# A change to a kernel

A Trainium2 kernel in raw Bass. Each change is traced through the code before it is run; then its result is given, and at the end why.

## The inputs

From the reference program:

~~~python
kernel_name = 'mk_conv_seq_d2_conv_nchw512_r2_9a7dbc'
~~~

The reference program's inputs, by name, type and shape:

~~~text
x: float32 [8, 256, 32, 32]
L0_conv_gamma: float32 [1, 256, 1, 1]
L0_conv_w_qkv: float32 [768, 256]
L0_conv_w_out: float32 [256, 256]
L0_conv_cpb_w0: float32 [64, 2]
L0_conv_cpb_b0: float32 [64]
L0_conv_cpb_w1: float32 [64, 64]
L0_conv_cpb_b1: float32 [64]
L0_conv_cpb_w2: float32 [8, 64]
L0_conv_cpb_b2: float32 [8]
L1_conv_Wf: float32 [32, 256]
L1_conv_bf: float32 [32]
L1_conv_Wg: float32 [32, 256]
L1_conv_bg: float32 [32]
L1_conv_Wh: float32 [256, 256]
L1_conv_bh: float32 [256]
L1_conv_gamma: float32 [1]
~~~

## The kernel

This version passes the check below. Parts that the changes do not touch are left out, as marked.

~~~python
from contextlib import ExitStack
import numpy as np
import concourse.bass as bass
from concourse import mybir
ALU = mybir.AluOpType
ACT = mybir.ActivationFunctionType
AX_X = mybir.AxisListType.X
F32 = mybir.dt.float32
F32R = mybir.dt.float32r
P = 128
HD = 32
HG = P // HD
# ... lines 13 to 15 left out
BIASED = 3
HP = HG // 2
P_SLOTS = 5
PV_LAG = 2
def two_layer_attention(nc, x, gamma, w_qkv, w_out, w0, b0, w1, b1, w2, b2,
                        Wf, bf, Wg, bg, Wh, bh, gamma1, rel_log, ident_in, out):
    B, C, H, W = x.shape
    N = H * W
    KC = C // P
    NT = N // P
    HALF = 512
    NHALF = N // HALF
    G = C // P
    ROWS = P // W
    DY, DX = 2 * H - 1, 2 * W - 1
# ... lines 31 to 34 left out
    KS = 3 * HD
    TG = NHALF * NT
    x_dram = x.rearrange("b (k p) h w -> b p k (h w)", p=P)
    out_dram = out.rearrange("b (k p) h w -> b p k (h w)", p=P)
    table_dram = nc.dram_tensor("bias_table", [G * HG, DY * DX], F32)
    q_dram = nc.dram_tensor("q_parts", [2, HG, HD, N], F32)
    k_dram = nc.dram_tensor("k_parts", [2, HG, HD, N], F32)
    lines_dram = nc.dram_tensor("bias_lines", [W, G * HG, DY, W], F32)
    with ExitStack() as ctx:
        def sb(name, shape, dt=F32):
            return ctx.enter_context(nc.sbuf_tensor(name, shape, dt))
        def sem(name):
            return ctx.enter_context(nc.semaphore(name))
        psum = ctx.enter_context(nc.psum_tensor("psum", [P, 8, HALF], F32))
        def pair(bank):
            return psum[:, bank:bank + 2, :].rearrange("p a b -> p (a b)")
        ident = sb("ident", [P, P])
# ... lines 52 to 56 left out
        wfgT = sb("wfgT", [P, KC, 2, KS])
        bfg = sb("bfg", [KS, 2])
        bh_all = sb("bh_all", [P, C])
        gamma_col = sb("gamma_col", [P, KC])
        gamma1_col = sb("gamma1_col", [P, 1])
# ... lines 62 to 68 stand in the diff
        rowsum = sb("rowsum", [P, HG * NT])
        lnsum = sb("lnsum", [P, HG * NT])
# ... lines 71 to 78 stand in the diff
        x1 = sb("x1", [P, KC, N])
        fg_stack = sb("fg_stack", [KS, 2, N], F32R)
# ... lines 81 to 85 left out
        rstd = o[:, 1, :]
# ... lines 87 to 120 left out
        def counted(name, per_batch):
            s = sem(name)
            credit[name] = (s, per_batch)
# ... lines 124 to 144 stand in the diff
        lines_loaded = sem("lines_loaded")
        per_batch = {name: k for name, (s, k) in credit.items()}
        SEMS = {name: s for name, (s, k) in credit.items()}
        def need(eng, name, b, n):
            value = b * per_batch[name] + (per_batch[name] + n)
            if isinstance(value, int):
                if value > 0:
                    eng.wait_ge(SEMS[name], value)
            elif eng is nc.sync:
                need_beside(eng, (lines_stored, 16 * W), (name, b, n))
            else:
                eng.wait_ge(SEMS[name], value)
        def need_beside(eng, constant, *waits):
            values = [(name, b * per_batch[name] + (per_batch[name] + n)) for name, b, n in waits]
            values = [(name, v if isinstance(v, int) else eng.to_reg(v)) for name, v in values]
            eng.wait_ge(*constant)
# ... lines 161 to 167 stand in the diff
        side_0 += [(8 + t, "v", t) for t in range(NT)] + [(7 + t, "keep_v", t) for t in range(NT)]
        side_0 += [(14 + i, "proj", i) for i in range(KC * NHALF * G)]
# ... lines 170 to 177 stand in the diff
        for t in range(NT):
# ... lines 179 to 192 stand in the diff
                        yield kind, arg, b - 1
                elif kind in AHEAD or (kind in QK and g == 1):
                    if not last:
# ... lines 196 to 220 stand in the diff
        def batches(eng, body):
            body(0, first=True, last=False)
# ... lines 223 to 229 stand in the diff
        def _(sp):
            for name in ("x_loaded", "res_loaded", "q_stored", "q_loaded", "k_stored", "k_loaded", "rows_loaded",
                         "y_stored"):
                sp.sem_inc(SEMS[name], per_batch[name])
            sp.dma_start(xn[:], x_dram[0]).then_inc(x_loaded, 16)
            n = 0
            for dst, src in (
                (ident[:], ident_in),
                (wq_raw, w_qkv.rearrange("(t p) c -> p t c", p=P)),
# ... lines 239 to 263 left out
            for x in range(W):
                src = table_dram.ap().rearrange("h (a w) -> h a w", w=DX)[:, :, W - 1 - x:2 * W - 1 - x]
# ... lines 266 to 271 left out
            def through_dram(dram, store_sem):
                sp.dma_start(dram.ap().rearrange("l h d n -> (h d) l n"), st[:].bitcast(F32)).then_inc(store_sem, 16)
            def q_rows(b, g, stacks_done):
                need(sp, "lo_ready", b, 2 * g + 1)
                need(sp, "q_loaded", b, g * Q_DMAS)
                through_dram(q_dram, q_stored)
# ... lines 278 to 285 stand in the diff
                through_dram(k_dram, k_stored)
            def k_in(b, g, chunk):
                need(sp, "k_stored", b, 16 * (g + 1))
                cols = slice(KCHUNKS[chunk], KCHUNKS[chunk + 1])
# ... lines 290 to 302 stand in the diff
            def result_out(b):
                need(sp, "y_ready", b, KC * NHALF)
                sp.dma_start(out_dram[b], x1[:]).then_inc(y_stored, 16)
            q_rows(0, 0, ("s_mm", -1, SN))
# ... lines 307 to 312 stand in the diff
                if not last:
# ... lines 314 to 333 stand in the diff
            sp.wait_ge(y_stored, 16 * (B + 1))
        @block.tensor
        def _(pe):
            for name in TENSOR:
                pe.sem_inc(SEMS[name], per_batch[name])
            pe.wait_ge(weights_loaded, 16 * N_WEIGHTS)
            pe.wait_ge(consts_set, 1)
            turned = 0
            for src in tiles_to_turn((wq_raw, wo_raw, wh_raw), (wf_raw, wg_raw), (w0_raw, w1_raw, w2_raw)):
                rows, cols = src.shape
                if turned >= 8:
                    pe.wait_ge(w_kept, turned - 7)
                pe.transpose(psum[0:cols, turned % 8, 0:rows], src, ident[0:rows, 0:rows]).then_inc(w_turned, 1)
# ... lines 347 to 361 left out
            def product(quantum, bank, lhsT, src, done, rows=P):
                half, k = divmod(quantum, KC)
                mm = pe.matmul(psum[0:rows, bank + half, :], lhsT(k), src[:, k, half * HALF:(half + 1) * HALF],
                               start=(k == 0), stop=(k == KC - 1))
                if quantum == NHALF * KC - 1:
                    mm.then_inc(SEMS[done], 1)
            def do(kind, arg, b, g, first, last, tail=False):
# ... lines 369 to 394 left out
                elif kind == "proj":
                    j, gg = divmod(arg, G)
                    c, half = divmod(j, NHALF)
# ... lines 398 to 403 left out
                    elif j >= 2 and gg == 0:
                        need(pe, "x1_ready", b, j - 1)
                    mm = pe.matmul(psum[:, 6 + j % 2, :], woutT[:, gg, c * P:(c + 1) * P],
# ... lines 407 to 419 stand in the diff
                    elif last:
                        need(pe, "o_ready", b + 1, NHALF)
                    elif not tail:
                        need(pe, "lo_ready", b + 2, 1)
                    for k in range(KC):
                        mm = pe.matmul(psum[:, 4 + arg % 2, 0:C], x1[:, k, arg * P:(arg + 1) * P], whT[:, k, :],
                                       start=(k == 0), stop=(k == KC - 1))
# ... lines 427 to 434 stand in the diff
                    mm.then_inc(SEMS["s1_mm"], 1)
                elif kind == "sa":
                    t, i = divmod(arg, QUANTA)
                    c, half = divmod(i, NHALF)
# ... lines 439 to 446 left out
                    mm = pe.matmul(psum[:, 4 + 2 * c + half, :], hs[:, t % 2, c * P:(c + 1) * P],
                                   attn1[t % 3][:, half * HALF:(half + 1) * HALF],
# ... lines 449 to 519 stand in the diff
                                need(pe, "y_ready", b - 1, KC * NHALF)
                        need(pe, "probs_ready", b, g * SN + (q - PV_LAG + 1) * HP)
                        for h in range(HG):
                            mm = pe.matmul(psum[h * HD:(h + 1) * HD, 4 + half, :],
# ... lines 524 to 526 left out
                        mm.then_inc(SEMS["pv_mm"], 1)
# ... lines 528 to 536 left out
                do(kind, arg, b, 1, False, False, tail=True)
        @block.scalar
        def _(act):
            nc.scalar.preload_act_table_set("natural_log_exp_and_others")
            for name in SCALAR:
                act.sem_inc(SEMS[name], per_batch[name])
            def do(kind, arg, b, g, first, last, tail=False):
                if kind == "square":
                    need(act, "k_stored", b - 1, 16 * G)
                    for k in range(KC):
                        need(act, "centered", b, k + 1)
                        nc.scalar.activation(squares[:, k, :], xn[:, k, :], ACT.Square).then_inc(SEMS["squared"], 1)
                elif kind == "rstd":
                    need(act, "var_mm", b, 1)
                    need(act, "proj_mm", b - 2, KC * NHALF)
                    nc.scalar.activation(lnvar, pair(4), ACT.Ln, bias=eps_col[:, 0:1]).then_inc(SEMS["rstd_ready"], 1)
                    need(act, "rstd_ready", b, 1)
                    nc.scalar.activation(rstd, lnvar, ACT.Exp, scale=-0.5).then_inc(SEMS["rstd_ready"], 1)
                elif kind == "high_q":
                    need(act, "qk_mm", b, 2 * (1 - g) + 1)
                    need(act, "k_stored", b, 16 * (1 - g))
                    nc.scalar.activation(st[:, 0, ::-1], pair(4), ACT.Copy, scale=SCALE).then_inc(SEMS["hi_ready"], 1)
                elif kind == "high_k":
                    need(act, "qk_mm", b, 2 * (1 - g) + 2)
                    need(act, "q_stored", b, 16 * (2 - g))
                    nc.scalar.activation(st[:, 0, :], pair(6), ACT.Copy).then_inc(SEMS["hi_ready"], 1)
                elif kind == "keep_v":
                    if arg == 0:
# ... lines 565 to 576 stand in the diff
                    need(act, "nmax1_ready", b, t + 1)
                    if t == 0:
                        need(act, "pv_mm", b + 1, 0 if tail else TG)
                    if t >= 3:
                        need(act, "sa_mm", b, t - 2)
                    if t == 2 and not tail and not last:
# ... lines 583 to 588 stand in the diff
                for g in range(G):
                    for m in range(A_TILES):
                        need(act, "a_max", b, g * A_TILES + m + 1)
# ... lines 592 to 609 stand in the diff
                            need(act, "pv_mm", b, g * TG + (n - P_SLOTS) // HP + 1)
                        elif n == 0:
                            need(act, "pv_mm", b, g * TG)
                            need(act, "sa_mm", b - 2 + g, NT)
# ... lines 614 to 627 stand in the diff
        @block.vector
        def _(dve):
            for name in VECTOR:
                dve.sem_inc(SEMS[name], per_batch[name])
            nc.vector.memset(mean_w[:], 1.0 / C)
            nc.vector.memset(k_stack[KS:KS + 2].bitcast(F32), 1.0)
            nc.vector.memset(eps_col[:], EPS).then_inc(consts_set, 1)
            dve.wait_ge(weights_loaded, 16 * N_WEIGHTS)
# ... lines 636 to 670 left out
            def do(kind, arg, b, g, first, tail=False):
# ... lines 672 to 680 left out
                        nc.vector.tensor_tensor(xn[:, k, :], xn[:, k, :], rstd, ALU.mult).then_inc(SEMS["normed"], 1)
# ... lines 682 to 685 left out
                elif kind == "low_k":
                    need(dve, "hi_ready", b, 2 * (1 - g) + 2)
                    nc.vector.tensor_tensor(st[:, 1, :], pair(6), st[:, 0, :].bitcast(F32),
                                            ALU.subtract).then_inc(SEMS["lo_ready"], 1)
                elif kind == "add_x":
                    c, half = divmod(arg, NHALF)
                    cols = slice(half * HALF, (half + 1) * HALF)
# ... lines 693 to 695 left out
                    nc.vector.tensor_tensor(x1[:, c, cols], x1[:, c, cols], psum[:, 6 + arg % 2, :],
# ... lines 697 to 708 stand in the diff
                    need(dve, "h_mm", b, arg + 1)
                    nc.vector.tensor_tensor(hT[:, arg, :], psum[:, 4 + arg % 2, 0:C], bh_all[:],
                                            ALU.add).then_inc(SEMS["h_ready"], 1)
                elif kind == "max1":
                    bank = 2 * (arg % 2) if tail else bank_of(g, first, ("s1", arg))
# ... lines 714 to 725 left out
                elif kind == "add_y":
                    need(dve, "sa_mm", b, NT)
                    for c in range(KC):
                        for half in range(NHALF):
                            cols = slice(half * HALF, (half + 1) * HALF)
                            nc.vector.scalar_tensor_tensor(x1[:, c, cols], psum[:, 4 + 2 * c + half, :],
                                                           gamma1_col[:, 0:1], x1[:, c, cols], ALU.mult,
                                                           ALU.add).then_inc(SEMS["y_ready"], 1)
            for kind in ("centre", "norm", "low_q", "low_k"):
                do(kind, 0, 0, 1, True)
# ... lines 736 to 783 stand in the diff
N_WEIGHTS = 16 + 6
def back(ap, start, count, total):
    first = total - 1 - start
    stop = first - count
    return ap[:, first:(stop if stop >= 0 else None):-1]
# ... lines 789 to 806 left out
def kernel(**inputs):
# ... lines 808 to 813 left out
    for name, a in named:
        arrays[f"in_{name}_dram"] = a
        args.append(nc.dram_tensor(f"in_{name}_dram", a.shape, mybir.dt.from_np(a.dtype), kind="ExternalInput").ap())
    for i, (shape, dtype) in enumerate(_OUTS):
        args.append(nc.dram_tensor(f"out_{i}_dram", shape, mybir.dt.from_np(np.dtype(dtype)),
# ... lines 819 to 822 left out
~~~

## The check

Each version is built for the chip and then run in the instruction-level simulator with its race detector on. The run must end, and the outputs must be finite and agree with the reference within bounds. A version can fail by a data race, a semaphore race, a deadlock, NaN or inf, wrong values, a read of memory that it has not written, or a refusal by the build. The simulator fills memory that was never written with NaN and refuses most reads of bytes that still belong to an earlier tile.

## Change 1, to the kernel above

~~~diff
--- before.py
+++ after.py
@@ -62,7 +62,7 @@
         bias_lines = sb("bias_lines_sb", [P, G * HG, NA * W])
         xn = sb("xn", [P, KC, N])
         st = sb("st", [P, 2, N], F32R)
-        q_stack = sb("q_stack", [KS + 2, G, HG, N], F32R)
+        q_stack = sb("q_stack", [KS + 2, G, NHALF, HG, HALF], F32R)
         k_stack = sb("k_stack", [KS + 2, HG, N], F32R)
         vT = sb("vT", [P, NT, C])
         nmax = sb("nmax", [P, HG * NT])
@@ -71,8 +71,8 @@
         invsum = sb("invsum", [P, HG * NT])
         shift = sb("shift", [P, 3, HG * NT])
         shift_hi = sb("shift_hi", [P, HG * NT], F32R)
-        shift_parts = sb("shift_parts", [P, 2, HG * NT])
-        shift_rows = sb("shift_rows", [2 * HG * NT, P], F32R)
+        shift_parts = sb("shift_parts", [P, NHALF, 2, HG * NT // NHALF])
+        shift_rows = sb("shift_rows", [HG * NT, NHALF, P], F32R)
         biased = sb("biased", [P, BIASED, N])
         probs = sb("probs", [P, P_SLOTS, 2, HALF])
         o = sb("o", [P, G, N])
@@ -124,21 +124,22 @@
             return s
         x_loaded = counted("x_loaded", 16)
         res_loaded = counted("res_loaded", 16)
-        Q_DMAS = 3 * 16
+        Q_DMAS = 3 * NHALF * 16
         K_DMAS = 2 * 3 * 16
         q_stored = counted("q_stored", G * 16)
         q_loaded = counted("q_loaded", G * Q_DMAS)
         k_stored = counted("k_stored", G * 16)
         k_loaded = counted("k_loaded", G * K_DMAS)
-        rows_loaded = counted("rows_loaded", G * 32)
+        rows_loaded = counted("rows_loaded", G * NHALF * 32)
         y_stored = counted("y_stored", 16)
-        TENSOR = dict(mean_mm=1, var_mm=1, qk_mm=2 * G, v_mm=NT, a_mm=G * HG * NT, shift_mm=G, s_mm=G * TG * HP,
-                      pv_mm=G * TG, proj_mm=KC * NHALF, fg_mm=2, h_mm=NT, s1_mm=NT, sa_mm=NT)
-        VECTOR = dict(centered=KC, normed=KC, lo_ready=2 * G, a_max=G * HG * NT, scaled=G, shifted=2 * G, split_hi=G,
-                      parts_ready=G, bias_added=G * TG * HP, x1_ready=KC * NHALF, fg_lo=2, h_ready=NT,
+        TENSOR = dict(mean_mm=1, var_mm=1, qk_mm=2 * G, v_mm=NT, a_mm=G * HG * NT, shift_mm=G * NHALF, s_mm=G * TG * HP,
+                      pv_mm=G * TG, proj_mm=KC * NHALF, fg_mm=3, h_mm=NT, s1_mm=NT, sa_mm=NT)
+        VECTOR = dict(centered=KC, normed=KC, lo_ready=2 * G, a_max=G * HG * NT, scaled=G * NHALF,
+                      shifted=2 * G * NHALF, split_hi=G * NHALF,
+                      parts_ready=G * NHALF, bias_added=G * TG * HP, x1_ready=KC * NHALF, fg_lo=3, h_ready=NT,
                       nmax1_ready=NT, rl1_ready=NT, hs_ready=NT, y_ready=KC * NHALF)
-        SCALAR = dict(squared=KC, rstd_ready=2, hi_ready=2 * G, v_ready=NT, sum_ready=G * HG * NT, ln_ready=2 * G,
-                      rows_ready=G, probs_ready=G * TG * HP, o_ready=G * NHALF, fg_hi=2, e1_ready=NT)
+        SCALAR = dict(squared=KC, rstd_ready=2, hi_ready=2 * G, v_ready=NT, sum_ready=G * HG * NT, ln_ready=2 * G * NHALF,
+                      rows_ready=G * NHALF, probs_ready=G * TG * HP, o_ready=G * NHALF, fg_hi=3, e1_ready=NT)
         for kind in (TENSOR, VECTOR, SCALAR):
             for name, n in kind.items():
                 counted(name, n)
@@ -161,7 +162,7 @@
             for name, v in values:
                 eng.wait_ge(SEMS[name], v)
         A_TILES = HG * NT
-        TAIL = A_TILES
+        HM = A_TILES // NHALF
         QUANTA = 4
         side_0 = [(i, "q", i) for i in range(QUANTA)] + [(3, "high_q", 0), (5, "low_q", 0)]
         side_0 += [(4 + i, "k", i) for i in range(QUANTA)] + [(9, "high_k", 0), (11, "low_k", 0)]
@@ -170,8 +171,7 @@
         side_0 += [(15 + 2 * j, "add_x", j) for j in range(KC * NHALF)]
         side_0 += [(20 + i, "mean", i) for i in range(QUANTA)] + [(23, "centre", 0), (24, "square", 0)]
         side_0 += [(24 + i, "f", i) for i in range(QUANTA)] + [(27, "high_f", 0), (29, "low_f", 0)]
-        side_0 += [(28 + i, "var", i) for i in range(QUANTA)] + [(31, "rstd", 0), (TAIL, "norm", 0)]
-        side_0 += [(TAIL, "g", i) for i in range(QUANTA)] + [(TAIL, "high_g", 0), (TAIL, "low_g", 0)]
+        side_0 += [(28 + i, "var", i) for i in range(QUANTA)] + [(31, "rstd", 0)]
         side_1 = [(i, "q", i) for i in range(QUANTA)] + [(3, "high_q", 0), (5, "low_q", 0)]
         side_1 += [(4 + i, "k", i) for i in range(QUANTA)] + [(9, "high_k", 0), (11, "low_k", 0)]
         side_1 += [(8 + t, "h", t) for t in range(NT)] + [(8 + t, "keep_h", t) for t in range(NT)]
@@ -179,14 +179,20 @@
             side_1 += [(12 + 2 * t, "s1", t), (12 + 2 * t, "max1", t), (12 + 2 * t, "exp1", t),
                        (14 + 2 * t, "scale_h", t)]
             side_1 += [(16 + 2 * t + i // 2, "sa", QUANTA * t + i) for i in range(QUANTA)]
-        side_1 += [(TAIL, "add_y", 0)]
+        for side in (side_0, side_1):
+            side += [(HM + 1, "ln", 0), (HM + 3, "shift", 0), (HM + 5, "turn", 0), (HM + 4, "keep_rows", 0)]
+        column_0 = [(1, "shift", 1), (4, "turn", 1), (3, "keep_rows", 1)]
+        column_0 += [(5, "g", 0), (5, "g", 1), (7, "high_g", 0), (8, "low_g", 0), (2, "norm", 0)]
+        column_0 += [(11, "g", 2), (11, "g", 3), (13, "high_g", 1), (14, "low_g", 1)]
+        column_1 = [(1, "add_y", 0), (1, "shift", 1), (4, "turn", 1), (3, "keep_rows", 1)]
+        SIDES = {(0, "rows"): side_0, (0, "columns"): column_0, (1, "rows"): side_1, (1, "columns"): column_1}
         LAYER_1 = ("proj", "add_x", "f", "high_f", "low_f", "g", "high_g", "low_g", "h", "keep_h", "s1", "max1",
                    "exp1", "scale_h", "sa", "add_y")
         AHEAD = ("mean", "centre", "square", "var", "rstd", "norm")
         QK = ("q", "high_q", "low_q", "k", "high_k", "low_k")
-        def side_work(g, b, m, first, last):
-            for at, kind, arg in (side_0, side_1)[g]:
-                if at != m:
+        def side_work(g, phase, n, b, first, last):
+            for at, kind, arg in SIDES[g, phase]:
+                if at != n:
                     continue
                 if kind in LAYER_1:
                     if not first:
@@ -196,25 +202,31 @@
                         yield kind, arg, b + 1
                 else:
                     yield kind, arg, b
-        PAIR_BANKS = (0, 2, 6)
-        S_SLOTS = len(PAIR_BANKS)
-        PAIR_BANKS = (0, 2, 6)
-        S_SLOTS = len(PAIR_BANKS)
+        SN = TG * HP
+        S_SLOTS = 3
         def ring(g, first):
             items = []
-            for m in range(A_TILES):
-                items.append(("a", m))
-                if g == 1 and not first:
-                    items += [("s1", arg) for at, kind, arg in side_1 if at == m and kind == "s1"]
-            return items
+            for phase, count in (("rows", A_TILES), ("columns", SN)):
+                for n in range(count):
+                    items.append((phase, n))
+                    for at, kind, arg in SIDES[g, phase]:
+                        if at == n and (kind == "turn" or (kind == "s1" and not first)):
+                            items.append((kind, arg))
+            start = items.index(("columns", 0))
+            banks = [(0, 2)[n % 2] for n in range(start)]
+            cycle = (banks[-2], banks[-1], 6)
+            banks += [cycle[n % S_SLOTS] for n in range(len(items) - start)]
+            return items, banks
         def bank_of(g, first, item):
-            return PAIR_BANKS[ring(g, first).index(item) % 2]
-        def before_in_slot(g, first, item):
-            items = ring(g, first)
+            items, banks = ring(g, first)
+            return banks[items.index(item)]
+        def before_in_bank(g, first, item):
+            items, banks = ring(g, first)
             n = items.index(item)
-            return items[n - 2] if n >= 2 else None
+            before = [i for i in range(n) if banks[i] == banks[n]]
+            return items[before[-1]] if before else None
         def alone(kinds):
-            for schedule in (side_0, side_1):
+            for schedule in SIDES.values():
                 for at, kind, arg in sorted(schedule, key=lambda entry: entry[0]):
                     if kind in kinds:
                         yield kind, arg, B - 1
@@ -223,7 +235,14 @@
             with eng.Fori(1, B - 1) as b:
                 body(b, first=False, last=False)
             body(B - 1, first=False, last=True)
-        SN = TG * HP
+        def row_tile(m):
+            r, rest = divmod(m, HM)
+            h, t = divmod(rest, NT // NHALF)
+            return r, h, (NHALF - 1 - r) * (NT // NHALF) + t
+        def column_tile(n):
+            q, j = divmod(n, HP)
+            half, t = divmod(q, NT)
+            return half, t, j
         KCHUNKS = (0, 3 * NT // 4 * P, N)
         block = ctx.enter_context(nc.Block())
         @block.sync
@@ -278,8 +297,10 @@
                 need(sp, "q_stored", b, 16 * (g + 1))
                 need(sp, *stacks_done)
                 for r, part in enumerate((0, 0, 1)):
-                    sp.dma_start(q_stack[r * HD:(r + 1) * HD, g].bitcast(F32),
-                                 q_dram.ap()[part].rearrange("h d n -> d h n")).then_inc(q_loaded, 16)
+                    for half in range(NHALF):
+                        sp.dma_start(q_stack[r * HD:(r + 1) * HD, g, half].bitcast(F32),
+                                     q_dram.ap()[part, :, :, half * HALF:(half + 1) * HALF]
+                                     .rearrange("h d n -> d h n")).then_inc(q_loaded, 16)
             def k_out(b, g):
                 need(sp, "lo_ready", b, 2 * g + 2)
                 need(sp, "k_loaded", b, g * K_DMAS)
@@ -290,13 +311,12 @@
                 for r, part in enumerate((0, 1, 0)):
                     sp.dma_start(k_stack[r * HD:(r + 1) * HD, :, cols].bitcast(F32),
                                  k_dram.ap()[part, :, :, cols].rearrange("h d n -> d h n")).then_inc(k_loaded, 16)
-            def shift_to_stack(b, g):
-                need(sp, "rows_ready", b, g + 1)
+            def shift_to_stack(b, g, r):
+                need(sp, "rows_ready", b, g * NHALF + r + 1)
                 for part in range(2):
-                    sp.dma_start(q_stack[KS + part:KS + part + 1, g].bitcast(F32)
+                    sp.dma_start(q_stack[KS + part:KS + part + 1, g, NHALF - 1 - r].bitcast(F32)
                                  .rearrange("p h (t n) -> p (h t) n", n=P),
-                                 shift_rows[part * HG * NT:(part + 1) * HG * NT, :]
-                                 .bitcast(F32)).then_inc(rows_loaded, 16)
+                                 shift_rows[part * HM:(part + 1) * HM, r, :].bitcast(F32)).then_inc(rows_loaded, 16)
             def residual_in(b):
                 need(sp, "y_stored", b, 0)
                 sp.dma_start(x1[:], x_dram[b]).then_inc(res_loaded, 16)
@@ -307,6 +327,8 @@
             k_out(0, 0)
             k_in(0, 0, 0)
             k_in(0, 0, 1)
+            def columns_done(b, g, chunk):
+                need(sp, "s_mm", b, g * SN + (SN - SN // NHALF) + KCHUNKS[chunk + 1] // P * HP)
             def element(b, first, last):
                 q_rows(b, 1, ("s_mm", b, 0))
                 k_out(b, 1)
@@ -314,20 +336,22 @@
                     need(sp, "v_mm", b, NT)
                     need(sp, "qk_mm", b, 2 * G)
                     sp.dma_start(xn[:], x_dram[b + 1]).then_inc(x_loaded, 16)
-                shift_to_stack(b, 0)
+                for r in range(NHALF):
+                    shift_to_stack(b, 0, r)
                 for chunk in range(2):
-                    need(sp, "s_mm", b, KCHUNKS[chunk + 1] // P * NHALF * HP)
+                    columns_done(b, 0, chunk)
                     k_in(b, 1, chunk)
                 if not last:
                     q_rows(b + 1, 0, ("s_mm", b, SN))
                     k_out(b + 1, 0)
-                shift_to_stack(b, 1)
+                for r in range(NHALF):
+                    shift_to_stack(b, 1, r)
                 if not first:
                     result_out(b - 1)
                 residual_in(b)
                 if not last:
                     for chunk in range(2):
-                        need(sp, "s_mm", b, SN + KCHUNKS[chunk + 1] // P * NHALF * HP)
+                        columns_done(b, 1, chunk)
                         k_in(b + 1, 0, chunk)
             batches(sp, element)
             result_out(B - 1)
@@ -407,13 +431,25 @@
                                    o[:, gg, half * HALF:(half + 1) * HALF], start=(gg == 0), stop=(gg == G - 1))
                     if gg == G - 1:
                         mm.then_inc(SEMS["proj_mm"], 1)
-                elif kind in ("f", "g"):
-                    t = ("f", "g").index(kind)
+                elif kind == "f":
                     if arg == 0:
                         need(pe, "x1_ready", b, KC * NHALF)
-                        if t:
-                            need(pe, "fg_lo", b, 1)
-                    product(arg, 6, lambda k: wfgT[:, k, t, :], x1, "fg_mm", rows=KS)
+                    product(arg, 6, lambda k: wfgT[:, k, 0, :], x1, "fg_mm", rows=KS)
+                elif kind == "g":
+                    half, k = divmod(arg, KC)
+                    if k == 0:
+                        if half:
+                            need(pe, "fg_lo", b, 2)
+                        elif tail:
+                            need(pe, "o_ready", b, G * NHALF)
+                        elif last:
+                            need(pe, "v_ready", b + 1, NT)
+                        else:
+                            need(pe, "rstd_ready", b + 2, 1)
+                    mm = pe.matmul(psum[0:KS, 5, :], wfgT[:, k, 1, :], x1[:, k, half * HALF:(half + 1) * HALF],
+                                   start=(k == 0), stop=(k == KC - 1))
+                    if k == KC - 1:
+                        mm.then_inc(SEMS["fg_mm"], 1)
                 elif kind == "h":
                     if arg >= 2:
                         need(pe, "h_ready", b, arg - 1)
@@ -427,8 +463,15 @@
                     mm.then_inc(SEMS["h_mm"], 1)
                 elif kind == "s1":
                     if arg == 0:
-                        need(pe, "fg_lo", b, 2)
-                    bank = slot_free(("s1", arg), b + 1, g, first, tail)
+                        need(pe, "fg_lo", b, 3)
+                    if tail:
+                        bank = 2 * (arg % 2)
+                        if arg < 2:
+                            need(pe, "bias_added", b, G * SN)
+                        else:
+                            need(pe, "e1_ready", b, arg - 1)
+                    else:
+                        bank = free_bank(("s1", arg), b + 1, g, first)
                     for half in range(NHALF):
                         mm = pe.matmul(psum[:, bank + half, :], fg_stack[:, 0, arg * P:(arg + 1) * P],
                                        fg_stack[:, 1, half * HALF:(half + 1) * HALF], start=True, stop=True)
@@ -449,71 +492,70 @@
                                    start=(t == 0), stop=(t == NT - 1))
                     if i == QUANTA - 1:
                         mm.then_inc(SEMS["sa_mm"], 1)
-            def slot_free(item, b, g, first, tail=False):
-                if tail:
-                    if item[1] < 2:
-                        need(pe, "bias_added", B - 1, G * SN)
+            def free_bank(item, b, g, first):
+                before = before_in_bank(g, first, item)
+                if before is not None:
+                    kind, n = before
+                    if kind == "rows":
+                        need(pe, "a_max", b, g * A_TILES + n + 1)
+                    elif kind == "s1":
+                        need(pe, "e1_ready", b - 1, n + 1)
+                    elif kind == "turn":
+                        need(pe, "rows_ready", b, g * NHALF + n + 1)
                     else:
-                        need(pe, "e1_ready", B - 1, item[1] - 1)
-                    return 2 * (item[1] % 2)
-                prior = before_in_slot(g, first, item)
-                if prior is None:
+                        need(pe, "bias_added", b, g * SN + n + 1)
+                elif item[0] == "rows":
                     need(pe, "bias_added", b, g * SN)
-                elif prior[0] == "a":
-                    need(pe, "a_max", b, g * A_TILES + prior[1] + 1)
+                elif first:
+                    need(pe, "lo_ready", b + g, 4 - 2 * g)
+                elif g == 0:
+                    need(pe, "fg_lo", b - 1, 1)
                 else:
-                    need(pe, "e1_ready", b - 1, prior[1] + 1)
+                    need(pe, "y_ready", b - 1, KC * NHALF)
                 return bank_of(g, first, item)
+            def beside(g, phase, n, b, first, last):
+                for kind, arg, e in side_work(g, phase, n, b, first, last):
+                    if kind == "turn":
+                        bank = free_bank((kind, arg), b, g, first)
+                        need(pe, "parts_ready", b, g * NHALF + arg + 1)
+                        pe.matmul(psum[0:2 * HM, bank, 0:P], shift_parts[:, arg].rearrange("p l m -> p (l m)"),
+                                  ident[:], start=True, stop=True).then_inc(SEMS["shift_mm"], 1)
+                    else:
+                        do(kind, arg, e, g, first, last)
             def rows_phase(b, g, first, last):
                 need(pe, "q_loaded", b, (g + 1) * Q_DMAS)
                 need(pe, "k_loaded", b, (g + 1) * K_DMAS)
                 for m in range(A_TILES):
-                    h, t = divmod(m, NT)
-                    bank = slot_free(("a", m), b, g, first)
+                    r, h, t = row_tile(m)
+                    bank = free_bank(("rows", m), b, g, first)
                     for half in range(NHALF):
-                        mm = pe.matmul(psum[:, bank + half, :], q_stack[0:KS, g, h, t * P:(t + 1) * P],
+                        mm = pe.matmul(psum[:, bank + half, :], q_stack[0:KS, g, t * P // HALF, h, t * P % HALF:t * P % HALF + P],
                                        back(k_stack[0:KS, h, :], half * HALF, HALF, N), start=True, stop=True)
                     mm.then_inc(SEMS["a_mm"], 1)
-                    for kind, arg, e in side_work(g, b, m, first, last):
-                        do(kind, arg, e, g, first, last)
-                for kind, arg, e in side_work(g, b, TAIL, first, last):
-                    do(kind, arg, e, g, first, last)
-                need(pe, "parts_ready", b, g + 1)
-                if g == 1 and not first:
-                    need(pe, "e1_ready", b - 1, NT)
-                pe.matmul(psum[0:2 * HG * NT, 0, 0:P], shift_parts[:].rearrange("p l m -> p (l m)"), ident[:],
-                          start=True, stop=True).then_inc(SEMS["shift_mm"], 1)
+                    beside(g, "rows", m, b, first, last)
             def columns_phase(b, g, first, last):
                 for q in range(TG + PV_LAG):
                     if q < TG:
-                        t, half = divmod(q, NHALF)
-                        for j in range(HP):
-                            n = q * HP + j
-                            if n == 0:
-                                need(pe, "rows_ready", b, g + 1)
-                                need(pe, "rows_loaded", b, 32 * (g + 1))
-                            elif n == 2:
-                                if first:
-                                    need(pe, "lo_ready", b + g, 4 - 2 * g)
-                                elif g == 0:
-                                    need(pe, "fg_lo", b - 1, 2)
-                                else:
-                                    need(pe, "y_ready", b - 1, KC * NHALF)
-                            elif n >= S_SLOTS:
-                                need(pe, "bias_added", b, g * SN + n - S_SLOTS + 1)
+                        for n in range(q * HP, (q + 1) * HP):
+                            half, t, j = column_tile(n)
+                            if q % NT == 0:
+                                need(pe, "rows_loaded", b, (g * NHALF + half + 1) * 32)
+                            bank = free_bank(("columns", n), b, g, first)
                             for i in range(2):
-                                mm = pe.matmul(psum[:, PAIR_BANKS[n % S_SLOTS] + i, :],
-                                               k_stack[:, 2 * j + i, t * P:(t + 1) * P],
-                                               back(q_stack[:, g, 2 * j + i, :], half * HALF, HALF, N),
+                                mm = pe.matmul(psum[:, bank + i, :], k_stack[:, 2 * j + i, t * P:(t + 1) * P],
+                                               q_stack[:, g, NHALF - 1 - half, 2 * j + i, ::-1],
                                                start=True, stop=True)
                             mm.then_inc(SEMS["s_mm"], 1)
+                            beside(g, "columns", n, b, first, last)
                     if q >= PV_LAG:
-                        t, half = divmod(q - PV_LAG, NHALF)
-                        if q == PV_LAG:
+                        half, t = divmod(q - PV_LAG, NT)
+                        if t == 0:
                             if g == 0:
                                 need(pe, "v_ready", b, NT)
                                 if not last:
                                     need(pe, "rstd_ready", b + 1, 1)
+                                if half:
+                                    need(pe, "fg_lo", b - 1, 3)
                             elif first:
                                 need(pe, "lo_ready", b + 1, 1)
                             else:
@@ -565,12 +607,30 @@
                         need(act, "pv_mm", b, 0)
                     need(act, "v_mm", b, arg + 1)
                     nc.scalar.copy(vT[:, arg, :], psum[:, 4 + arg % 2, 0:C]).then_inc(SEMS["v_ready"], 1)
-                elif kind in ("high_f", "high_g"):
-                    t = ("high_f", "high_g").index(kind)
-                    need(act, "fg_mm", b, t + 1)
+                elif kind == "high_f":
+                    need(act, "fg_mm", b, 1)
                     need(act, "s1_mm", b, 0)
-                    nc.scalar.activation(fg_stack[:, t, :], pair(6)[0:KS], ACT.Identity,
-                                         bias=bfg[:, t:t + 1]).then_inc(SEMS["fg_hi"], 1)
+                    nc.scalar.activation(fg_stack[:, 0, :], pair(6)[0:KS], ACT.Identity,
+                                         bias=bfg[:, 0:1]).then_inc(SEMS["fg_hi"], 1)
+                elif kind == "high_g":
+                    need(act, "fg_mm", b, arg + 2)
+                    nc.scalar.activation(fg_stack[:, 1, arg * HALF:(arg + 1) * HALF], psum[0:KS, 5, :], ACT.Identity,
+                                         bias=bfg[:, 1:2]).then_inc(SEMS["fg_hi"], 1)
+                elif kind == "ln":
+                    u = g * NHALF + arg
+                    cols = slice(arg * HM, (arg + 1) * HM)
+                    need(act, "sum_ready", b, g * A_TILES + (arg + 1) * HM)
+                    need(act, "shifted", b, 2 * u - 2)
+                    nc.scalar.activation(lnsum[:, cols], rowsum[:, cols], ACT.Ln).then_inc(SEMS["ln_ready"], 1)
+                    need(act, "ln_ready", b, 2 * u + 1)
+                    nc.scalar.activation(invsum[:, cols], lnsum[:, cols], ACT.Exp,
+                                         scale=-1.0).then_inc(SEMS["ln_ready"], 1)
+                elif kind == "keep_rows":
+                    u = g * NHALF + arg
+                    need(act, "shift_mm", b, u + 1)
+                    need(act, "rows_loaded", b, 32 * (u - 1))
+                    nc.scalar.copy(shift_rows[:, arg, :],
+                                   psum[0:2 * HM, bank_of(g, first, ("turn", arg)), 0:P]).then_inc(SEMS["rows_ready"], 1)
                 elif kind == "exp1":
                     t = arg
                     bank = 2 * (t % 2) if tail else bank_of(g, first, ("s1", t))
@@ -583,6 +643,15 @@
                         need(act, "normed", b + 2, KC)
                     nc.scalar.activation(attn1[t % 3], pair(bank), ACT.Exp, bias=nmax1[:, t:t + 1],
                                          accum_out=l1[:, t:t + 1]).then_inc(SEMS["e1_ready"], 1)
+            def output(b, g, half, last):
+                if g == 0:
+                    need(act, "proj_mm", b - 1, KC * NHALF)
+                else:
+                    need(act, "sa_mm", b - 1, NT)
+                    if not last:
+                        need(act, "normed", b + 1, KC)
+                need(act, "pv_mm", b, g * TG + (half + 1) * NT)
+                nc.scalar.copy(o[:, g, half * HALF:(half + 1) * HALF], psum[:, 4 + half, :]).then_inc(SEMS["o_ready"], 1)
             for kind in ("square", "rstd", "high_q", "high_k"):
                 do(kind, 0, 0, 1, True, False)
             def element(b, first, last):
@@ -592,18 +661,9 @@
                         nc.scalar.activation(biased[:, m % BIASED, :], biased[:, m % BIASED, :], ACT.Exp, scale=-1.0,
                                              bias=nmax[:, m:m + 1],
                                              accum_out=rowsum[:, m:m + 1]).then_inc(SEMS["sum_ready"], 1)
-                        for kind, arg, e in side_work(g, b, m, first, last):
+                        for kind, arg, e in side_work(g, "rows", m, b, first, last):
                             do(kind, arg, e, g, first, last)
-                    need(act, "sum_ready", b, (g + 1) * A_TILES)
-                    need(act, "shifted", b, 2 * g)
-                    nc.scalar.activation(lnsum[:], rowsum[:], ACT.Ln).then_inc(SEMS["ln_ready"], 1)
-                    need(act, "ln_ready", b, 2 * g + 1)
-                    nc.scalar.activation(invsum[:], lnsum[:], ACT.Exp, scale=-1.0).then_inc(SEMS["ln_ready"], 1)
-                    need(act, "shift_mm", b, g + 1)
-                    need(act, "rows_loaded", b, 32 * g)
-                    nc.scalar.copy(shift_rows[:], psum[0:2 * HG * NT, 0, 0:P]).then_inc(SEMS["rows_ready"], 1)
-                    for kind, arg, e in side_work(g, b, TAIL, first, last):
-                        do(kind, arg, e, g, first, last)
+                    do("ln", 1, b, g, first, last)
                     for n in range(SN):
                         need(act, "bias_added", b, g * SN + n + 1)
                         if n >= P_SLOTS:
@@ -614,14 +674,11 @@
                         nc.scalar.activation(probs[:, n % P_SLOTS], biased[:, n % BIASED, :]
                                              .rearrange("p (i n) -> p i n", i=2),
                                              ACT.Exp).then_inc(SEMS["probs_ready"], 1)
-                    if g == 0:
-                        need(act, "proj_mm", b - 1, KC * NHALF)
-                    elif not last:
-                        need(act, "normed", b + 1, KC)
-                    for half in range(NHALF):
-                        need(act, "pv_mm", b, g * TG + TG - NHALF + half + 1)
-                        nc.scalar.copy(o[:, g, half * HALF:(half + 1) * HALF],
-                                       psum[:, 4 + half, :]).then_inc(SEMS["o_ready"], 1)
+                        if n == SN // NHALF + (PV_LAG + 1) * HP - 1:
+                            output(b, g, 0, last)
+                        for kind, arg, e in side_work(g, "columns", n, b, first, last):
+                            do(kind, arg, e, g, first, last)
+                    output(b, g, 1, last)
             batches(act, element)
             for kind, arg, b in alone(LAYER_1):
                 do(kind, arg, b, 1, False, False, tail=True)
@@ -697,12 +754,33 @@
                                             ALU.add).then_inc(SEMS["x1_ready"], 1)
                 elif kind in ("low_f", "low_g"):
                     t = ("low_f", "low_g").index(kind)
-                    lo = 2 - t
-                    rows = slice(lo * HD, (lo + 1) * HD)
-                    need(dve, "fg_hi", b, t + 1)
-                    nc.vector.scalar_tensor_tensor(fg_stack[rows, t, :], pair(6)[rows], bfg[rows, t:t + 1],
-                                                   fg_stack[rows, t, :].bitcast(F32), ALU.add,
+                    rows = slice((2 - t) * HD, (3 - t) * HD)
+                    cols = slice(arg * HALF, (arg + 1) * HALF) if t else slice(0, N)
+                    src = psum[rows, 5, :] if t else pair(6)[rows]
+                    need(dve, "fg_hi", b, t + arg + 1)
+                    nc.vector.scalar_tensor_tensor(fg_stack[rows, t, cols], src, bfg[rows, t:t + 1],
+                                                   fg_stack[rows, t, cols].bitcast(F32), ALU.add,
                                                    ALU.subtract).then_inc(SEMS["fg_lo"], 1)
+                elif kind == "shift":
+                    u = g * NHALF + arg
+                    cols = slice(arg * HM, (arg + 1) * HM)
+                    need(dve, "a_max", b, g * A_TILES + (arg + 1) * HM)
+                    need(dve, "ln_ready", b, 2 * u + 2)
+                    need(dve, "shift_mm", b, u - 1)
+                    nc.vector.tensor_tensor(shift[:, 0, cols], rowsum[:, cols], invsum[:, cols],
+                                            ALU.mult).then_inc(SEMS["scaled"], 1)
+                    need(dve, "scaled", b, u + 1)
+                    nc.vector.scalar_tensor_tensor(shift[:, 1, cols], shift[:, 0, cols], -1.0, lnsum[:, cols],
+                                                   ALU.add, ALU.add).then_inc(SEMS["shifted"], 1)
+                    need(dve, "shifted", b, 2 * u + 1)
+                    nc.vector.tensor_tensor(shift[:, 2, cols], nmax[:, cols], shift[:, 1, cols],
+                                            ALU.subtract).then_inc(SEMS["shifted"], 1)
+                    need(dve, "shifted", b, 2 * u + 2)
+                    nc.vector.tensor_copy(shift_hi[:, cols], shift[:, 2, cols]).then_inc(SEMS["split_hi"], 1)
+                    need(dve, "split_hi", b, u + 1)
+                    nc.vector.tensor_copy(shift_parts[:, arg, 0], shift_hi[:, cols].bitcast(F32))
+                    nc.vector.tensor_tensor(shift_parts[:, arg, 1], shift[:, 2, cols], shift_hi[:, cols].bitcast(F32),
+                                            ALU.subtract).then_inc(SEMS["parts_ready"], 1)
                 elif kind == "keep_h":
                     if arg == 0:
                         need(dve, "pv_mm", b + 1, 0 if tail else TG)
@@ -736,48 +814,31 @@
             def element(b, first, last):
                 for g in range(G):
                     for m in range(A_TILES):
-                        h, t = divmod(m, NT)
+                        r, h, t = row_tile(m)
                         a0 = (H - ROWS - ROWS * t) * W
                         free = (("sum_ready", b, g * A_TILES + m - BIASED + 1) if m >= BIASED else
                                 ("probs_ready", b, g * SN))
                         need_beside(dve, (lines_loaded, 16 * ROWS), ("a_mm", b, g * A_TILES + m + 1), free)
-                        nc.vector.tensor_tensor_reduce(biased[:, m % BIASED, :], pair(bank_of(g, first, ("a", m))),
+                        nc.vector.tensor_tensor_reduce(biased[:, m % BIASED, :], pair(bank_of(g, first, ("rows", m))),
                                                        bias_lines[:, g * HG + h, a0:a0 + N], -1.0, BIG, ALU.add,
                                                        ALU.min, nmax[:, m:m + 1]).then_inc(SEMS["a_max"], 1)
-                        for kind, arg, e in side_work(g, b, m, first, last):
+                        for kind, arg, e in side_work(g, "rows", m, b, first, last):
                             do(kind, arg, e, g, first)
-                    need(dve, "a_max", b, (g + 1) * A_TILES)
-                    need(dve, "ln_ready", b, 2 * g + 2)
-                    need(dve, "shift_mm", b, g)
-                    nc.vector.tensor_tensor(shift[:, 0], rowsum[:], invsum[:], ALU.mult).then_inc(SEMS["scaled"], 1)
-                    need(dve, "scaled", b, g + 1)
-                    nc.vector.scalar_tensor_tensor(shift[:, 1], shift[:, 0], -1.0, lnsum[:], ALU.add,
-                                                   ALU.add).then_inc(SEMS["shifted"], 1)
-                    need(dve, "shifted", b, 2 * g + 1)
-                    nc.vector.tensor_tensor(shift[:, 2], nmax[:], shift[:, 1],
-                                            ALU.subtract).then_inc(SEMS["shifted"], 1)
-                    need(dve, "shifted", b, 2 * g + 2)
-                    nc.vector.tensor_copy(shift_hi[:], shift[:, 2]).then_inc(SEMS["split_hi"], 1)
-                    need(dve, "split_hi", b, g + 1)
-                    nc.vector.tensor_copy(shift_parts[:, 0], shift_hi[:].bitcast(F32))
-                    nc.vector.tensor_tensor(shift_parts[:, 1], shift[:, 2], shift_hi[:].bitcast(F32),
-                                            ALU.subtract).then_inc(SEMS["parts_ready"], 1)
-                    for kind, arg, e in side_work(g, b, TAIL, first, last):
-                        do(kind, arg, e, g, first)
                     for n in range(SN):
-                        q, j = divmod(n, HP)
-                        t, half = divmod(q, NHALF)
+                        half, t, j = column_tile(n)
                         a0 = (half * (H // NHALF) - ROWS * t + H - ROWS) * W
                         need(dve, "s_mm", b, g * SN + n + 1)
                         if n >= BIASED:
                             need(dve, "probs_ready", b, g * SN + n - BIASED + 1)
                         elif n == 0:
                             need(dve, "sum_ready", b, (g + 1) * A_TILES)
-                        bank = PAIR_BANKS[n % S_SLOTS]
+                        bank = bank_of(g, first, ("columns", n))
                         nc.vector.tensor_tensor(biased[:, n % BIASED, :].rearrange("p (i n) -> p i n", i=2),
                                                 psum[:, bank:bank + 2, :],
                                                 bias_lines[:, g * HG + 2 * j:g * HG + 2 * j + 2, a0:a0 + HALF],
                                                 ALU.add).then_inc(SEMS["bias_added"], 1)
+                        for kind, arg, e in side_work(g, "columns", n, b, first, last):
+                            do(kind, arg, e, g, first)
             batches(dve, element)
             for kind, arg, b in alone(LAYER_1):
                 do(kind, arg, b, 1, False, tail=True)
~~~

### Trace

1. Hunks in order.
- `q_stack` becomes `[KS+2, G, NHALF, HG, HALF]`; `shift_parts` and `shift_rows` split by half.
- Semaphore totals: `rows_loaded`, `shift_mm`, `scaled`, `shifted`, `split_hi`, `parts_ready`, `ln_ready`, `rows_ready` doubled; `fg_mm`, `fg_hi`, `fg_lo` become 3; `Q_DMAS` becomes 96.
- Schedules: `ln`, `shift`, `turn`, `keep_rows` per half; `norm`, `g`, `high_g`, `low_g`, `add_y` move to column lists.
- `ring` and `bank_of` now cover rows, columns, `s1` and `turn`; `alone` walks four lists.
- `row_tile` and `column_tile` order tiles by half.
- Sync engine: `q_rows` per half, `shift_to_stack(b, g, r)`, `columns_done`.
- Tensor engine: `g` moves from banks 6/7 to bank 5, per half; `free_bank`, `beside`, new PV order.
- Scalar engine: `high_g`, `ln`, `keep_rows`, `output`. Vector engine: `low_g`, `shift`, new column loop.

2. Shapes. QUANTA is 4 and matches NHALF*KC, so KC=2 and C=256. With NHALF=2 and N=1024: NT=8, G=2, HG=4, HP=2, TG=16, SN=32, A_TILES=32, HM=16. `shift_rows` has 32 partitions and `keep_rows` reads `psum[0:2 * HM...]`, also 32. Per part, the DMA reads 16 rows of 128 and writes 4 heads times 4 tiles of 128. `row_tile` with r=0 gives t from 4 to 7, matching `q_stack[..., NHALF - 1 - r]` = half 1. Columns half 0 read `NHALF - 1 - half` = 1. Rows and half agree. Total element counts are unchanged.

3. Can waits on `rows_loaded` be met by mixed DMAs? For half 0 the tensor engine waits for 32 more. The r=1 pair is issued only after `rows_ready` for r=1, set by `keep_rows` 1, which needs `turn` 1. That is issued at column n=4, after the half-0 wait passed on the tensor engine. The two counts cannot mix.

4. Can the half-0 shift chain in the rows phase stall? Scalar `ln` at m=17 needs 16 sums. Vector `shift` at 19 needs `ln_ready` 2u+2. Scalar `keep_rows` at 20 waits for `turn` at tensor m=21. Row 21 needs a bank freed by about row 19, which the vector engine does before its `shift`. Vector m=22 needs `sum_ready` of m=20, incremented before `keep_rows`. No cycle. For group 1, `exp1` at m=20 precedes the appended `keep_rows` in the list, so an `s1` ahead in the ring is released too.

5. Half 1 in columns: `do("ln", 1, ...)` runs before the columns; vector `shift` 1 at n=1; `keep_rows` 1 at scalar n=3; `turn` 1 at tensor n=4. Column 4 needs only `bias_added` of column 1. From the column start, `turn` is item 5 and takes bank 6, last used by column 2, freed by `bias_added`. Column 7 is item 8, again bank 6, and waits `rows_ready`. This drains.

6. Group 1, bank 6 first use: column 2 waits `y_ready` in full. Vector `add_y` is at n=1 and needs `sa_mm`, whose last `sa` is at row 16+14+1=31. It is before the columns, so there is no cycle. Group 0 waits `fg_lo` 1, the last read of pair(6) by `low_f`. Closed.

7. Bank 5 in the steady loop. `g` half 0 at n=5 waits `need(pe, "rstd_ready", b + 2, 1)`, which with e=b-1 is the var read of pair(4) for the next element. `g` half 1 at n=11 waits `fg_lo` 2, given by `low_g` 0 at vector n=8 after `high_g` 0 at scalar n=7. Scalar n=7 needs PV quantum 2, issued after tensor n=7. PV half 0 writes only bank 4. PV half 1 starts at q=10 and waits `need(pe, "fg_lo", b - 1, 3)`. In the loop every reader of bank 5 is followed by a wait before the next write, and the later `h` follows that PV.

8. Bank 5 in the tail. `alone` walks `SIDES.values()`: side_0, column_0, side_1, column_1. Keeping LAYER_1 kinds, the tensor engine sees proj 0..7, f 0..3, g 0..3, then h 0..7, and s1 and sa. The tail `do` is called with `first=False, last=False, tail=True`.
g 0 waits `o_ready`; g 2 waits `fg_lo` 2; g 3 ends with `fg_mm` 3 on bank 5.
Readers of that product: scalar `high_g` 1 reads `psum[0:KS, 5, :]` after `fg_mm` 3; vector `low_g` 1 reads `psum[rows, 5, :]` after `fg_hi` 3 and increments `fg_lo` to 3.
Next writer: h 1, into `psum[:, 4 + arg % 2, 0:C]`, which is bank 5, columns 0 to 255, all partitions. Does h wait for `fg_lo` 3?

9. The branches of `h`: `if arg >= 2` waits `h_ready`, false for 0 and 1; `elif last` is false; `elif not tail` is false. So h 0 and h 1 issue with no wait. h 0 uses bank 4, whose reader `output` was covered by `o_ready`. h 1 uses bank 5 right after g 3. The first `fg_lo` 3 wait in the tail is at `s1` arg 0, later than all h. `h_ready` at h 2 follows h 1, so it cannot protect it. The old `g` went to `product(arg, 6, ...)`, banks 6 and 7, which h never touched; the move to bank 5 created the overlap.

10. Could something else order it? Vector `keep_h` comes after `low_g` in its queue, but it only waits for h 1; it does not hold the tensor engine. Lines 528 to 536 left out hold the tail loop header; the printed call passes straight to `do`. PSUM page of the Trainium skill: two different engines on one bank and quadrant at once collide, and the bank must be guarded by a semaphore. Here the tensor write and the scalar and vector reads have none, and they share bytes: columns 0 to 255, on partitions 0 to 95 for the scalar read and 32 to 63 for the vector read.

11. Does anything fail before? `fg_lo` at b=0 with half set: -3+3+3=3, met by the initial increment of 3. `fg_hi` counts: `low_f` 1, `low_g` t+arg+1 = 2, 3, matching. `fg_stack[:, 1]` rewriting is covered by the `s1_mm` wait of `high_f`, earlier on the same scalar queue. `keep_rows` waits `rows_loaded` 32*(u-1); each slot is used every second u, so that count covers its last load. `shift_parts` reuse waits `shift_mm` u-1, likewise right.

12. Weighing: the loop is guarded, but the tail leaves h 1's write to bank 5 unordered against the reads in `high_g` 1 and `low_g` 1, on every schedule. Wrong values would follow from the same overwrite, but the race is the first thing met. The forecast is a data race in PSUM bank 5 after the last element.

Verdict before the run: it fails with a data race (chance of passing: 7 in 100).

### Result

The version failed with a data race.

~~~text
PsumBankConflict: PSUM bank conflict (core 0): Activation READ(psum) and the earlier PE WRITE(psum) both use PSUM bank 5, partitions 0-31, and nothing orders them: the earlier instruction is PE instruction #4057 and engine Activation is only synchronized with PE instructions through #4054.
Prior Instruction I-2948 :  PE Matmult out=[dt.float32@psum_set+2560:[[4096, 128], [1, 256]]] in=[dt.float32@whT_set:[[512, 128], [1, 256]], dt.float32@x1_set+128:[[2048, 128], [1, 128]]] start_tensor_calc=True stop_tensor_calc=False tile_size=(128, 128) tile_position=(0, 0) 
Current Instruction I-4611 : ACT Activation wait:S[fg_mm]>=27 out=[dt.float32r@fg_stack_set+1536:[[2048, 96], [1, 512]]] in=[dt.float32@psum_set+2560:[[4096, 96], [1, 512]], dt.float32@bfg_set+1:[[2, 96], [1, 1]], 1, 0] func=ActivationFunctionType.Identity  update:S[fg_hi]++1
~~~

## Trying a fix

Steps 8 and 9 found it. I-2948 writes offset 2560, which is bank 5, from `x1` +128: tail `h` 1. I-4611 writes `fg_stack` +1536: `high_g` 1. `h` 1 must wait for `fg_lo` 3, which covers both readers.

~~~diff
--- before.py
+++ after.py
@@ -458,4 +458,6 @@
                     elif not tail:
                         need(pe, "lo_ready", b + 2, 1)
+                    elif arg == 1:
+                        need(pe, "fg_lo", b, 3)
                     for k in range(KC):
                         mm = pe.matmul(psum[:, 4 + arg % 2, 0:C], x1[:, k, arg * P:(arg + 1) * P], whT[:, k, :],
~~~

`low_g` 1 increments `fg_lo` after waiting for `high_g` 1, so one wait orders both reads of bank 5 before `h` 1. In the tail neither reader depends on an `h`, so no cycle arises, and the count 3 matches the batch total. `s1` 0 already waits for it later. A pass is likely; the remaining risk is a second fault hidden in left-out lines or in the reordered tail. Chance of passing: 87 in 100.

The patched version passed the check.

The pass confirms that the added wait closes the bank 5 gap and that no second fault shows in the check; the patched version was not run on a chip. The patch cures the fault. It gives up only the overlap of tail `h` 1 with `high_g` 1 and `low_g` 1. `h` 0 stays free. The loop's branches are untouched, and the printed code shows no other place to mend.

## Why change 1 failed

The deciding rule is in the message and in the Trainium skill's PSUM page: accesses by two engines to one bank and quadrant must be ordered, directly or through other waits. That page reports a collision error and wrong data, so a chip is exposed to harm (not run).

Before the change the `h` branches were the same, but `g` used `product(arg, 6, ...)`, banks 6 and 7. Bank 5 then had no such reader, so `h` 1 needed no wait there.

The trace in hindsight. Steps 8 and 9 decided it.

Step 4 is false in "Vector m=22 needs `sum_ready` of m=20". The count is 22 - 3 + 1 = 20, so the last sum needed is that of m=19. The no-cycle finding stands.

Step 9 is false in "later than all h". `s1` 0 is at 12 and `h` t at 8 + t, so in the sorted list it follows h 0 to 4 and precedes h 5 to 7. It still comes after h 1.

Step 2 took NHALF=2 without its inputs. The message's strides 512 (KC*C) and 2048 (KC*N) agree with C=256 and N=1024.

Step 10 set aside a left-out loop header. The result shows nothing there orders the pair.

To carry over. When a product moves to another PSUM bank, list the accesses to that bank before and after it, in the tail as well as the loop. Check that waits order each pair from two engines that share a quadrant, and evaluate each wait branch with the flags and arguments of the call that reaches it.
